# A change to a kernel

A Trainium2 kernel in raw Bass. Each change is traced through the code before it is run; then its result is given, and at the end why.

## The inputs

The reference program's inputs, by name, type and shape:

~~~text
x: float32 [8, 256, 128]
cond_8: float32 [8, 8]
L0_cond_W_base: float32 [128, 128]
L0_cond_b_base: float32 [128]
L0_cond_As: float32 [8, 16, 128]
L0_cond_Bs: float32 [8, 128, 16]
L0_ffn_ln1_w: float32 [128]
L0_ffn_ln1_b: float32 [128]
L0_ffn_ln2_w: float32 [128]
L0_ffn_ln2_b: float32 [128]
L0_ffn_smha_sim: float32 [128, 8]
L0_ffn_smha_gates: float32 [8]
L0_ffn_q_proj: float32 [8, 128, 128]
L0_ffn_k_proj: float32 [8, 128, 128]
L0_ffn_v_proj: float32 [8, 128, 128]
L0_ffn_o_proj: float32 [8, 128, 128]
L0_ffn_moe_sim: float32 [128, 8]
L0_ffn_moe_gates: float32 [8]
L0_ffn_w1: float32 [8, 128, 128]
L0_ffn_w2: float32 [8, 128, 128]
L1_cond_W_up: float32 [8, 256, 128]
L1_cond_b_up: float32 [8, 256]
L1_cond_W_gate: float32 [8, 256, 128]
L1_cond_b_gate: float32 [8, 256]
L1_cond_W_down: float32 [8, 128, 256]
L1_cond_b_down: float32 [8, 128]
L1_ffn_wg: float32 [128, 16]
L1_ffn_bg: float32 [16]
L1_ffn_w1: float32 [16, 128, 32]
L1_ffn_b1: float32 [16, 32]
L1_ffn_w2: float32 [16, 32, 128]
L1_ffn_b2: float32 [16, 128]
L1_ffn_gamma: float32 [128]
L1_ffn_beta: float32 [128]
L2_cond_skill_gate: float32 [8, 128, 512]
L2_cond_skill_up: float32 [8, 128, 512]
L2_cond_skill_down: float32 [8, 512, 128]
L2_cond_shared_gate: float32 [128, 512]
L2_cond_shared_up: float32 [128, 512]
L2_cond_shared_down: float32 [512, 128]
L2_ffn_phi_w: float32 [2048, 128]
L2_ffn_phi_b: float32 [2048]
L2_ffn_expert_w: float32 [64, 128, 128]
L2_ffn_expert_b: float32 [64, 128]
L3_cond_weight: float32 [8, 128, 128]
L3_cond_mask: float32 [128, 128]
L3_cond_bias: float32 [128]
L3_ffn_Wq: float32 [128, 128]
L3_ffn_Wk_c: float32 [128, 32]
L3_ffn_Wv_c: float32 [128, 32]
L3_ffn_Wk: float32 [32, 128]
L3_ffn_Wv: float32 [32, 128]
L3_ffn_Wo: float32 [128, 128]
L3_ffn_W_shared_in: float32 [128, 512]
L3_ffn_W_shared_out: float32 [256, 128]
L3_ffn_W1_shared: float32 [128, 512]
L3_ffn_W2_experts: float32 [8, 256, 128]
L3_ffn_Wg_gate: float32 [128, 2]
L3_ffn_We_gate: float32 [128, 8]
L3_ffn_group_bias: float32 [2]
L3_ffn_expert_bias: float32 [8]
L3_ffn_norm1_w: float32 [128]
L3_ffn_norm2_w: float32 [128]
~~~

## The kernel

This version passes the check below. Parts that the changes do not touch are left out, as marked.

~~~python
import numpy as np
import concourse.bass as bass
from concourse import mybir
from contextlib import ExitStack
F32 = mybir.dt.float32
BF16 = mybir.dt.bfloat16
U32 = mybir.dt.uint32
I32 = mybir.dt.int32
ALU = mybir.AluOpType
ACT = mybir.ActivationFunctionType
X = mybir.AxisListType.X
P = 128
T = 256
K = 2
NB = 8
U = 2
NI = NB // U
E = 8
EPS = 1e-5
RMS_EPS = 1e-6
NEG = -1e30
HEADS, DH = 16, 8
AVM = 64 + 8
STACK = 9 * DH
DC = 32
HALF = 1024
NSLOT = 64
PSLOT = 32
ST = 16
SCALE0 = float(1.0 / np.sqrt(np.float32(P)))
SCALE3 = float(1.0 / np.sqrt(np.float32(DH)))
CONSTS = {}
def _constants():
    cols = []
    def put(name, a):
        a = np.asarray(a, np.float32)
        full = np.zeros((P, a.shape[1]), np.float32)
        full[:a.shape[0]] = a
        at = sum(c.shape[1] for c in cols)
        CONSTS[name] = (at, at + a.shape[1], a.shape[0])
        cols.append(full)
    k = np.arange(P)
    put("ident", np.eye(P))
    put("ones", np.ones((P, P)))
    put("causal", np.concatenate([np.where(k[None] <= k[:, None], 0, NEG), np.zeros((P, P)),
                                  np.where(k[None] <= k[:, None], 0, NEG)], 1))
    put("samep", (k[:, None] % PSLOT == k[None] % PSLOT))
    pair = np.arange(0, DH, 2, dtype=np.float32) / np.float32(DH)
    inv = (np.float32(1.0) / np.float32(10000.0) ** pair).astype(np.float32)
    ang = np.arange(T, dtype=np.float32)[:, None] * inv[None]
    d = k % DH
    put("cos", np.cos(ang)[:, d // 2].T)
    put("sin", np.sin(ang)[:, d // 2].T * np.where(d % 2 == 0, -1, 1)[:, None])
    put("headg", (k[:, None] % 32 // DH == np.arange(4)[None]))
    put("selR", (k[:, None] % 32 == 2 * (k[:, None] // 32) + np.arange(2 * P)[None] // P))
    c8 = np.arange(8 * P)[None]
    put("selM", (k[:, None] % 32 == 16 * (c8 // (4 * P)) + 4 * (c8 % (4 * P) // P) + c8 % P // 32))
    put("selD", (np.arange(64)[:, None] % 32 == np.arange(HALF)[None] // PSLOT))
    put("selP", (np.arange(64)[:, None] % PSLOT == k[None] % PSLOT))
    put("selG", ((k[:, None] % 32 < 8) & (k[:, None] % 4 == np.arange(4 * P)[None] // P)))
    put("ones3", np.ones((3, P)))
    put("later", np.tril(np.ones((3, 2)), -1))
    return np.concatenate(cols, 1)
_CONST_ARRAY = _constants()
NF32 = CONSTS["selM"][0]
NBF = CONSTS["ones3"][1] - NF32
ORDER_A = {
# ... lines 68 to 87 left out
    GTR1.5 AF0.7 LX.4 EX.6 VC.6 PTC.6 GX0.7 GTR0.7 SI0.5 RW0.7 RW1.7 SI1.5 QKC.7 DN.5 AF1.6 EX.7 LX.5 GX1.6 VC.7
    PTC.7 GU0.6 GU1.6 GTR1.6 AF1.7 SI0.6 GU0.7 GX1.7 SI1.6 GTR1.7 GU1.7 DN.6 LX.6 SI0.7 SI1.7 DN.7 LX.7""",
    "DVE": """
    LN0.0 NH0.0 GA0.0 GB0.0 GE0.0 LN0.1 S8A0.0 NH0.1 S8A1.0 GA0.1 MXA.0 GB0.1 GE0.1 S8B0.0 S8B1.0 S8A0.1 LN0.2
    S8A1.1 NH0.2 LN1.0 NH1.0 MXA.1 GA1.0 GB1.0 GA0.2 GE1.0 S8B0.1 GB0.2 S8B1.1 S8M0.0 GE0.2 S8M1.0 LN1.1 NH1.1
    X1.0 LN0.3 HM0.0 GA1.1 S8A0.2 NH0.3 S8A1.2 HM1.0 GB1.1 GE1.1 GA0.3 LA.0 GB0.3 MXA.2 S8M0.1 GE0.3 S8M1.1 L1.0
    S8B0.2 S8B1.2 X1.1 S8A0.3 S8A1.3 LN1.2 HM0.1 NH1.2 HM1.1 LN0.4 MXA.3 GA1.2 NH0.4 LA.1 GB1.2 L1.1 GE1.2 GA0.4
# ... lines 95 to 99 left out
    S8B1.7 S8M0.6 S8M1.6 LN1.7 NH1.7 X1.6 GA1.7 HM0.6 GB1.7 GE1.7 HM1.6 S8M0.7 LA.6 S8M1.7 L1.6 X1.7 HM0.7 HM1.7
    LA.7 L1.7""",
    "POOL": """
    RA0.0 RG0.0 RA0.1 RG0.1 PH.0 RA0.2 RA1.0 RG1.0 RG0.2 PX.0 RA1.1 RA0.3 RG1.1 RG0.3 RA1.2 RA0.4 RG1.2 RG0.4
    RA1.3 RG1.3 RA0.5 RG0.5 RA0.6 RA1.4 RG1.4 RG0.6 RA1.5 RG1.5 RA0.7 RG0.7 RA1.6 RG1.6 RA1.7 RG1.7""",
}
ORDER_BD = {
# ... lines 107 to 208 left out
class Signals:
    def __init__(self, sem):
        self.stores_left = sem("stores_left")
        self.setup_loaded = sem("setup_loaded")
        self.w0_loaded = sem("w0_loaded")
        self.consts_loaded = sem("consts_loaded")
        self.cond_diff = sem("cond_diff")
        self.consts_bf = sem("consts_bf")
        self.setup_ready = sem("setup_ready")
        self.setup_mm = sem("setup_mm")
        self.weff_ready = sem("weff_ready")
        self.sim_ready = sem("sim_ready")
        self.sig_exp = sem("sig_exp")
        self.route_cond_ready = sem("route_cond_ready")
        self.inputs0 = sem("inputs0")
        self.inputs1 = sem("inputs1")
        self.second0 = sem("second0")
        self.second1 = sem("second1")
# ... lines 227 to 267 left out
        self.l1_exp = sem("l1_exp")
        self.route_ready = sem("route_ready")
        self.route_T = sem("route_T")
        self.route_copied = sem("route_copied")
        self.mask_ready = sem("mask_ready")
        self.b_loaded = sem("b_loaded")
        self.phib_ready = sem("phib_ready")
# ... lines 275 to 365 left out
def build(nc, A, out):
    with ExitStack() as ctx:
        def sb(name, shape, dt=F32):
            return ctx.enter_context(nc.sbuf_tensor(name, shape, dt))
        def per_stream(name, shape, dt=F32):
            return [sb(f"{name}{u}", shape, dt) for u in range(U)]
        PS = [ctx.enter_context(nc.psum_tensor(f"ps{u}", [P, 4, 512], F32)) for u in range(U)]
        PF = [PS[u][:, :, :].rearrange("p b c -> p (b c)") for u in range(U)]
        cst = sb("cst", [P, NF32])
        cbf = sb("cbf", [P, NBF], BF16)
        cpart = sb("cpart", [P, 2])
        condc = sb("condc", [P, NB, E])
        def con(name):
            a, b, rows = CONSTS[name]
            if a >= NF32:
                return cbf[0:rows, a - NF32:b - NF32]
            return cst[0:rows, a:b]
        ident, identb = con("ident"), sb("identb", [P, P], BF16)
        ones = con("ones")
        cos, sin = con("cos"), con("sin")
        arena_words = 35382
        arena = sb("arena", [P, arena_words])
        cbf_f32 = arena[:, arena_words - NBF:arena_words]
        def region(first=0):
            at = [first]
            def take(shape, dt=F32):
                n = int(np.prod(shape[1:]))
                words = n if dt != BF16 else (n + 1) // 2
                v = arena[0:shape[0], at[0]:at[0] + words]
                at[0] += words
                assert at[0] <= arena_words, at[0]
                if dt != F32:
                    v = v.bitcast(dt)
                if len(shape) == 3:
                    v = v.rearrange("p (a b) -> p a b", a=shape[1])
                if len(shape) == 4:
                    v = v.rearrange("p (a b c) -> p a b c", a=shape[1], b=shape[2])
                return v
            return take
        cond = sb("cond", [P, NB, E])
        top = sb("top", [P, NB, 8])
        idx = sb("idx", [P, NB, 8], U32)
        sumb = sb("sumb", [P, NB])
        wsel = sb("wsel", [P, NB, 2])
        x2R, uR = sb("x2R", [P, NB, T]), sb("uR", [P, NB, T])
        mcR = sb("mcR", [67, NB, T], BF16)
        neg16 = sb("half_neg", [P, 8])[:, :]
# ... lines 413 to 427 left out
        ascat, bscat, wbaseT = ta([P, P]), ta([P, P]), ta([P, P])
        bbase = ta([P, P])
        w16 = ta([P, NB])
        bsw = ta([P, NB, P])
        weff = ta([P, NB, P])
        lnp = ta([P, 4])
        sims = [ta([P, E]) for _ in range(2)]
        simsq = ta([P, 2, E])
        simn, simt = ta([P, 2 * E]), ta([P, 2 * E])
        gsig = [ta([P, E]) for _ in range(2)]
        wg1, bg1 = ta([P, 16]), ta([P, 16])
        EXPW = 3 * T + 5
        wexp = [ta([P, EXPW]) for _ in range(U)]
        hsT = [yT[0][:, :, :], yT[1][:, :, :], ta([P, K, P])]
        def gate_pairs(shape):
            return [[ta(shape) for _ in range(U)] for _ in range(2)]
# ... lines 444 to 463 left out
        rs = [ta([P, K]) for _ in range(U)]
        xacc = sb("xacc", [P, ST, P])
        wb3 = sb("wb3", [P, NB, P])
        tb = region()
        w3y = tb([P, NB, P])
        phiC = tb([P, 2 * HALF])
        l1w1, l1w2 = tb([P, 4, P]), tb([P, 4, P])
# ... lines 471 to 475 left out
        HID_AT = NB * P + 2 * HALF + 8 * P + 4 + 2 * P + 2 + 12 * P + HALF
# ... lines 477 to 483 left out
        phib_d = nc.dram_tensor("phib_scratch", (3, 2 * HALF), BF16).ap()
# ... lines 485 to 529 left out
        EBB_AT = HID_AT + 10 * 2048 + 2048 + 2048 + 8 * P + 2 * P + 11 * ST + P
# ... lines 531 to 554 left out
        s = Signals(lambda name: ctx.enter_context(nc.semaphore(name)))
        out_stored = [s.out_stored0, s.out_stored1]
        second = [s.second0, s.second1]
        def at(b, n=1, k=0):
            return n * b + k + 1
        def loaded(b, dmas):
            return 16 * NI + 16 * dmas * (b // 2 + 1)
        def walk(order, step):
            for word in order.split():
                name, b = word.split(".")
                step(name, int(b))
        def nth(engine, steps, word):
            words = ORDER_A[engine].split()
            return sum(w.split(".")[0] in steps.split() for w in words[:words.index(word) + 1])
        setup_loads = []
        def arriving(dst, name):
            setup_loads.append((dst, A[name]))
        w0_loads = [(w0[n], "L0_" + k) for n, k in (("q", "q_proj"), ("k", "k_proj"), ("v", "v_proj"), ("o", "o_proj"),
                                                    ("w1", "w1"), ("w2", "w2"))]
        arriving(cst[:, :], "consts_f")
        for dst, n in ((ascat, "As"), (bscat, "Bs"), (wbaseT, "W_baseT"), (bbase, "b_base"), (w16, "cond16"),
                       (lnp, "ln"), (sims[0], "smha_sim"), (sims[1], "moe_sim"), (gsig[0], "smha_gates"),
                       (gsig[1], "moe_gates"), (wg1, "wg1"), (bg1, "bg1"), (cond[:, :, :], "cond_bc"),
                       (condc[:, :, :], "cond_bc")):
            arriving(dst, n)
        b_loads = [(l1w1, "l1w1"), (l1w2, "l1w2"), (l1b1, "l1b1"), (l1b2, "l1b2"), (l1g, "l1g"), (shw, "shared"),
                   (phiC, "phiC"), (phib, "phib"), (w3raw[:, :, :], "w3"), (mask3[:, :], "mask3")]
        c_loads = [(ebb, "expert_b")]
        d_loads = [(b3c, "bias3"), (wq, "Wq"), (wqs, "Wqs"), (wk, "Wk"),
                   (wks, "Wks"), (wkcT, "Wk_cT"), (wvcT, "Wv_cT"), (wv, "Wv"), (wo3, "Wo"), (wsi, "W_si"), (w1s, "W1_s"),
                   (wso, "W_so"), (w2e, "W2_e"), (wge, "Wge"), (bge, "bge"), (n1w, "n1w"), (n2w, "n2w")]
        block = ctx.enter_context(nc.Block())
        @block.sync
        def _(sp):
            for dst, src in setup_loads:
                sp.dma_start(dst, src).then_inc(s.setup_loaded, 16)
            sp.dma_start(x2R[:, 0, :], A["x"][0]).then_inc(s.inputs0, 16)
            for b in range(1, NB):
                sp.dma_start(x2R[:, b, :], A["x"][b]).then_inc(s.inputs1, 16)
            for dst, src in w0_loads:
                sp.dma_start(dst, A[src]).then_inc(s.w0_loaded, 16)
            for dst, n in b_loads:
                sp.dma_start(dst, A[n]).then_inc(s.b_loaded, 16)
            sp.wait_ge(s.route_cond_ready, 1)
            def step_a(n, b):
                u = b % 2
                if n == "LE":
                    e = sp.value_load(idx[0:1, b, 0:1], min_val=0, max_val=E - 1)
                    if b >= 2:
                        sp.wait_ge(s.y1_ready, at(b - 2))
                    sp.dma_start(wexp[u], A["l1_experts"][e]).then_inc(second[u], 16)
            walk(ORDER_A["SP"], step_a)
            sp.wait_ge(s.a_done, 1)
            def step_b(n, b):
                u = b % 2
                if n == "LOAD":
                    chosen = [sp.value_load(idx[0:1, b, m:m + 1], min_val=0, max_val=E - 1) for m in range(2)]
                    if b >= 2:
                        sp.wait_ge(s.uC_mm, at(b - 2))
                    for m in range(2):
                        sp.dma_start(skw[u][:, m], A["skills"][chosen[m]]).then_inc(second[u], 16)
                if n in ("EWA", "EWB"):
                    h = ("EWA", "EWB").index(n)
                    sp.wait_ge(s.z_mm, at(4 * h + 3))
                    sp.dma_start(ew_c[h], A["expert_w"][h]).then_inc(s.ew_loaded, 16)
                if n == "EBD":
                    sp.wait_ge(s.xt_added, 4 * NB)
                    sp.wait_ge(s.mcT_ready, NB)
                    sp.wait_ge(s.selp_loaded, 16)
                    for dst, n in c_loads:
                        sp.dma_start(dst, A[n]).then_inc(s.c_loaded, 16)
                    for dst, n in d_loads:
                        sp.dma_start(dst, A[n]).then_inc(s.d_loaded, 16)
            def step_d(n, b):
                u = b % 2
                if n == "ST":
                    sp.wait_ge(s.out_ready, at(b))
                    sp.dma_start(out[b], xC[u][:, :]).then_inc(out_stored[u], 16)
            def step_bd(n, b):
                step_b(n, b)
                step_d(n, b)
            walk(ORDER_BD["SP"], step_bd)
            for u in range(2):
                sp.wait_ge(out_stored[u], 16 * NI)
            sp.sem_inc(s.stores_left, 1)
        @block.tensor
        def _(pe):
            mm, tr = nc.tensor.matmul, nc.tensor.transpose
            all_setup = 16 * len(setup_loads)
            pe.wait_ge(s.setup_loaded, all_setup)
            pe.wait_ge(s.setup_ready, 1)
            for h in range(2):
                last = mm(PF[0][:, h * 512:(h + 1) * 512], ascat,
                          bsw[:, 4 * h:4 * h + 4, :].rearrange("p b o -> p (b o)"), start=True, stop=True)
            last.then_inc(s.setup_mm, 1)
            pe.wait_ge(s.setup_ready, 2)
            mm(PF[1][:, 0:2 * E], ones, simsq.rearrange("p a e -> p (a e)"), start=True, stop=True).then_inc(s.setup_mm, 1)
            pe.wait_ge(s.weff_ready, 1)
            pe.wait_ge(s.sim_ready, 1)
            pe.wait_ge(s.consts_bf, 1)
            wide, narrow = PS[0], PS[1]
            front, back, mid, tail = (narrow[:, j, :] for j in range(4))
            def step_a(n, b):
                u = b % 2
                if n == "COND":
                    if b == 0:
                        pe.wait_ge(s.inputs0, 16)
                    else:
                        pe.wait_ge(s.inputs1, 16 * (NB - 1))
                        pe.wait_ge(s.gateT_ready, nth("ACT", "GTR0 GTR1", f"GTR0.{b - 1}"))
                    for k in range(K):
                        last = mm(front[:, k * P:(k + 1) * P], x2R[:, b, k * P:(k + 1) * P], weff[:, b, :], start=True, stop=True)
                    last.then_inc(s.cond0_mm, 1)
                for g in range(2):
                    bank = (front, back)[g]
                    if n == f"NT{g}":
                        pe.wait_ge(s.nT_ready, nth("DVE", "NH0 NH1", f"NH{g}.{b}"))
                        for k in range(K):
                            last = tr(bank[:, T + k * P:T + (k + 1) * P], nhT[g][u][:, k, :], ident)
                        last.then_inc(s.nT_T, 1)
                    if n == f"LOG{g}":
                        pe.wait_ge(s.nC_ready, nth("ACT", "AF0 AF1", f"AF{g}.{b}"))
                        for k in range(K):
                            mm(bank[:, k * 16:k * 16 + E], nrm[g][u][:, k * P:(k + 1) * P], sims[g], start=True, stop=True)
                        pe.wait_ge(s.sq_ready, nth("ACT", "AF0 AF1", f"AF{g}.{b}"))
# ... lines 680 to 683 left out
                    if n == f"GTR{g}":
                        pe.wait_ge(s.gate_ready, nth("DVE", "GE0 GE1", f"GE{g}.{b}"))
                        for k in range(K):
                            last = tr(bank[:, T + k * P:T + (k + 1) * P], gate4[g][u][:, k].rearrange("p c r -> p (c r)"), ident)
# ... lines 688 to 698 left out
                        last.then_inc(s.gate_bc, 1)
                if n == "QK":
                    if b == 0:
                        pe.wait_ge(s.w0_loaded, 16 * len(w0_loads))
                    else:
                        pe.wait_ge(s.attn_scaled, at(b - 1, 2, 1))
                    for j, w in enumerate(("q", "k")):
# ... lines 706 to 710 left out
                if n == "VT":
                    pe.wait_ge(s.scaled0, at(b, 2, 1))
                    if b == 0:
                        pe.wait_ge(s.w0_loaded, 16 * len(w0_loads))
                    if b >= 2:
                        pe.wait_ge(s.l1_diff, at(b - 2))
                    for k in range(K):
# ... lines 718 to 733 left out
                    mm(mid[:, 0:T], vT[u][:, 0, :], attT[u][:, 0:T], start=True, stop=False)
                    mm(mid[:, P:T], vT[u][:, 1, :], attT[u][:, T:3 * P], start=False, stop=True).then_inc(s.attn_mm, 1)
                if n == "O1":
                    if b > 0:
                        pe.wait_ge(s.gateT_ready, nth("ACT", "GTR0 GTR1", f"GTR1.{b - 1}"))
                    for k in range(K):
                        for e in range(E):
# ... lines 741 to 789 left out
                    last.then_inc(s.l1_logit_mm, 1)
            walk(ORDER_A["PE"], step_a)
            pe.wait_ge(s.b_loaded, 16 * len(b_loads))
            pe.wait_ge(s.a_done, 1)
            for b in range(NB):
                if b == 3:
                    pe.wait_ge(s.route_ready, 1)
# ... lines 797 to 1127 left out
            def step_bd(n, b):
                step_b(n, b)
                step_d(n, b)
            walk(ORDER_BD["PE"], step_bd)
        @block.scalar
        def _(act):
            av = nc.scalar.activation
            act.dma_start(cbf_f32, A["consts_b"]).then_inc(s.consts_loaded, 16)
            act.dma_start(cpart[:, :], A["consts_p"]).then_inc(s.consts_loaded, 16)
            act.wait_ge(s.consts_loaded, 32)
            av(cbf[:, :], cbf_f32, ACT.Copy)
            act.wait_ge(s.setup_loaded, 16 * len(setup_loads))
            av(identb[:, :], ident, ACT.Copy).then_inc(s.consts_bf, 1)
            for g in range(2):
                last = av(gsig[g], gsig[g], ACT.Exp, scale=-1.0)
            last.then_inc(s.sig_exp, 1)
            act.wait_ge(s.cond_diff, 1)
            av(cond[:, :, :], cond[:, :, :], ACT.Exp)
            av(wsel[:, :, :], wsel[:, :, :], ACT.Exp).then_inc(s.sig_exp, 1)
            act.drain()
            wide, narrow = PS[0], PS[1]
            front, back, mid, tail = (narrow[:, j, :] for j in range(4))
            def step_a(n, b):
                u = b % 2
                for g in range(2):
                    bank = (front, back)[g]
                    if n == f"AF{g}":
# ... lines 1155 to 1161 left out
                        av(nrm[g][u][:, :], bank[:, T:2 * T], ACT.Identity, scale=lnp[:, 2 * g:2 * g + 1],
                           bias=lnp[:, 2 * g + 1:2 * g + 2])
                        act.drain().then_inc(s.nC_ready, 1)
                        av(nsq[g][u][:, :], nrm[g][u][:, :], ACT.Square).then_inc(s.sq_ready, 1)
                    if n == f"GX{g}":
                        act.wait_ge(s.gdiff, nth("DVE", "GB0 GB1", f"GB{g}.{b}"))
                        av(gd[g][u], gd[g][u], ACT.Exp).then_inc(s.gexp, 1)
                    if n == f"GTR{g}":
                        act.wait_ge(s.gate_T, nth("PE", "GTR0 GTR1", f"GTR{g}.{b}"))
                        if b > 0:
                            act.wait_ge(s.gate_bc, nth("PE", "SPR0 SPR1", f"SPR{g}.{b - 1}"))
                        av(gateR[g], bank[:, T:2 * T], ACT.Copy).then_inc(s.gateT_ready, 1)
                for h in range(2):
                    if n == f"RW{h}":
# ... lines 1176 to 1178 left out
                        av(rwB[u][:, 4 * h:4 * h + 4, :].rearrange("p e t -> p (e t)"),
                           wide[:, 2 * h:2 * h + 2, :].rearrange("p c t -> p (c t)"), ACT.Copy).then_inc(s.gateB_ready, 1)
                    if n == f"GU{h}":
                        act.wait_ge(s.moe_hid, at(b, 2, h))
# ... lines 1183 to 1275 left out
            def step_d(n, b):
# ... lines 1277 to 1313 left out
                if n in ("AV0", "AV1"):
                    gp = int(n[2])
                    act.wait_ge(s.attn_mm, NB + at(b, 2, gp))
                    av(avS[:, 2 * gp:2 * gp + 2, :].rearrange("p g t -> p (g t)"), low[:, 2, :],
                       ACT.Copy).then_inc(s.av_read, 1)
                if n == "SAT":
                    act.wait_ge(s.sa_T, at(b))
                    av(saC[:, :], low[:, 2, 0:T], ACT.Copy).then_inc(s.saC_ready, 1)
                if n == "SQ1":
                    act.wait_ge(s.o_mm, NB + at(b))
# ... lines 1324 to 1326 left out
                if n == "X5T":
                    act.wait_ge(s.x5_T, at(b))
                    if b > 0:
                        act.wait_ge(s.ff_mm, at(b - 1, 4, 3))
                    av(x5C[:, :], low[:, 2, 0:T], ACT.Copy).then_inc(s.x5C_ready, 1)
                if n == "G3":
                    act.wait_ge(s.gdiff, 2 * NB + at(b))
                    av(gsm, gsm, ACT.Exp).then_inc(s.gexp, 1)
                for q in range(4):
                    if n == f"FF{q}":
# ... lines 1337 to 1343 left out
            def step_bd(n, b):
                step_b(n, b)
                step_d(n, b)
            walk(ORDER_BD["ACT"], step_bd)
        @block.vector
        def _(dve):
            V = nc.vector
            dr = dve.drain
            def rsqrt(y, v, t):
                dr()
                V.tensor_scalar(t.bitcast(I32), v.bitcast(I32), 1, None, ALU.logical_shift_right)
                dr()
                V.tensor_scalar(y.bitcast(I32), t.bitcast(I32), -1.0, float(0x5F3759DF), ALU.mult, ALU.add)
                V.tensor_scalar(v, v, -0.5, None, ALU.mult)
                for _ in range(3):
                    dr()
                    V.tensor_tensor(t, y, y, ALU.mult)
                    dr()
                    V.tensor_tensor(t, t, v, ALU.mult)
                    dr()
                    V.scalar_tensor_tensor(y, t, 1.5, y, ALU.add, ALU.mult)
                dr()
            dve.wait_ge(s.setup_loaded, 16 * len(setup_loads))
            for b in range(NB):
                last = V.tensor_scalar(bsw[:, b, :], bscat, w16[:, b:b + 1], 2.0, ALU.mult, ALU.mult)
            last.then_inc(s.setup_ready, 1)
            for g in range(2):
                last = V.tensor_tensor(simsq[:, g, :], sims[g], sims[g], ALU.mult)
            last.then_inc(s.setup_ready, 1)
            for b in range(NB):
                V.max(top[:, b, :], cond[:, b, :])
# ... lines 1375 to 1379 left out
            V.tensor_tensor(cond[:, :, :], cond[:, :, :], top[:, :, 0:1].to_broadcast(bcE), ALU.subtract)
            V.tensor_tensor(wsel[:, :, :], top[:, :, 0:2], top[:, :, 0:1].to_broadcast([P, NB, 2]), ALU.subtract)
            dr().then_inc(s.cond_diff, 1)
            dve.wait_ge(s.sig_exp, 2)
            V.reduce_sum(sumb[:, :], cond[:, :, :], X)
            dr()
            V.reciprocal(sumb[:, :], sumb[:, :])
            dr()
            V.tensor_tensor(wsel[:, :, :], wsel[:, :, :], sumb[:, :].unsqueeze(2).to_broadcast([P, NB, 2]), ALU.mult)
            dr()
            V.reduce_sum(sumb[:, :], wsel[:, :, :], X)
            dr()
            V.reciprocal(sumb[:, :], sumb[:, :])
            dr()
            V.tensor_tensor(wsel[:, :, :], wsel[:, :, :], sumb[:, :].unsqueeze(2).to_broadcast([P, NB, 2]), ALU.mult)
            dr()
            V.tensor_scalar(top[:, :, 2:4], wsel[:, :, :], 1.0 / 12, None, ALU.mult)
            dr()
            V.scalar_tensor_tensor(wsel[:, :, :], wsel[:, :, :], 1.0 - 1.0 / 12, top[:, :, 2:4], ALU.mult, ALU.add)
            dr().then_inc(s.route_cond_ready, 1)
            for g in range(2):
                V.tensor_scalar(gsig[g], gsig[g], 1.0, None, ALU.add)
            dr()
            for g in range(2):
                V.reciprocal(gsig[g], gsig[g])
            dr()
            dve.wait_ge(s.setup_mm, 1)
            V.tensor_tensor(weff, PF[0][:, 0:1024].rearrange("p (b o) -> p b o", b=NB),
                            wbaseT.unsqueeze(1).to_broadcast([P, NB, P]), ALU.add)
            dr().then_inc(s.weff_ready, 1)
            dve.wait_ge(s.setup_mm, 2)
            V.tensor_scalar(simn, PF[1][:, 0:2 * E], 1e-24, None, ALU.max)
            rsqrt(simsq.rearrange("p a e -> p (a e)"), simn, simt)
            for g in range(2):
                V.tensor_tensor(sims[g], sims[g], simsq[:, g, :], ALU.mult)
            dr().then_inc(s.sim_ready, 1)
            wide, narrow = PS[0], PS[1]
            front, back, mid, tail = (narrow[:, j, :] for j in range(4))
            def step_a(n, b):
                u = b % 2
                hs = hsT[b % 3]
                for g in range(2):
                    bank = (front, back)[g]
                    ps = bank[:, 0:32].rearrange("p (k c) -> p k c", k=K)
                    full = [P, K, E]
# ... lines 1425 to 1445 left out
                    if n == f"NH{g}":
                        dve.wait_ge(s.zn_rstd, nth("POOL", "RA0 RA1", f"RA{g}.{b}"))
                        if b >= 2:
                            dve.wait_ge(s.nT_T, nth("PE", "NT0 NT1", f"NT{g}.{b - 2}"))
# ... lines 1450 to 1453 left out
                    if n == f"GA{g}":
                        dve.wait_ge(s.logit_mm, nth("PE", "LOG0 LOG1", f"LOG{g}.{b}"))
                        V.tensor_scalar(gss[g][u], ps[:, :, E], 1e-24, None, ALU.max).then_inc(s.ss_ready, 1)
                    if n == f"GB{g}":
                        L, D, S, m8, low0, top0 = gl_[g][u], gd[g][u], gs_[g][u], gm_[g][u], glow[g][u], gtop[g][u]
                        dve.wait_ge(s.rn_ready, nth("POOL", "RG0 RG1", f"RG{g}.{b}"))
                        for k in range(K):
                            V.scalar_tensor_tensor(L[:, k, :], ps[:, k, 0:E], grn[g][u][:, k:k + 1], gsig[g], ALU.mult, ALU.subtract)
# ... lines 1462 to 1583 left out
            dr().then_inc(s.route_ready, 1)
            dve.wait_ge(s.route_T, 1)
            V.tensor_copy(rR, PF[0][:, 0:T])
            dr().then_inc(s.route_copied, 1)
            for _ in range(T // 2 // 8):
                V.max(rm8, rR)
                dr()
# ... lines 1591 to 1597 left out
            def step_b(n, b):
# ... lines 1599 to 1622 left out
                if n == "X2":
                    dve.wait_ge(s.zn_aff, at(b))
                    V.tensor_tensor(x2R[:, b, :], x2R[:, b, :], sqC[u][:, :], ALU.add).then_inc(s.x2_ready, 1)
                for q in range(6):
                    if n == f"SU{q}":
# ... lines 1628 to 1701 left out
            def step_d(n, b):
# ... lines 1703 to 1810 left out
                for r in range(4):
                    if n == f"RM{r}":
                        k, c = r // 2, r % 2
                        dve.wait_ge(s.rt_mm, at(b, 4, r))
                        V.tensor_tensor(routed[:, k, c * 512:(c + 1) * 512].rearrange("p (d e) -> p d e", e=E),
                                        low[:, 3, :].rearrange("p (d e) -> p d e", e=E),
                                        gsc[:, k, :].unsqueeze(1).to_broadcast([P, 64, E]), ALU.mult).then_inc(s.rt_read, 1)
                if n == "RR":
                    dr()
# ... lines 1820 to 1833 left out
            def step_bd(n, b):
                step_b(n, b)
                step_d(n, b)
            walk(ORDER_BD["DVE"], step_bd)
        @block.gpsimd
        def _(pool):
            G = nc.gpsimd
            pool.wait_ge(s.setup_mm, 1)
            G.memset(neg16, -0.5)
            G.memset(gate_words, 0.0)
            pool.drain()
            def step_a(n, b):
                u = b % 2
                for g in range(2):
                    if n == f"RA{g}":
                        pool.wait_ge(s.zn_stats, nth("DVE", "LN0 LN1", f"LN{g}.{b}"))
                        G.tensor_scalar(lnva[g][u], lnmv[g][u][:, :, 1], EPS, None, ALU.add)
                        pool.drain()
                        G.tensor_tensor(lnrs[g][u], lnva[g][u], half_neg, ALU.pow).then_inc(s.zn_rstd, 1)
                    if n == f"RG{g}":
                        pool.wait_ge(s.ss_ready, nth("DVE", "GA0 GA1", f"GA{g}.{b}"))
                        G.tensor_tensor(grn[g][u], gss[g][u], half_neg, ALU.pow).then_inc(s.rn_ready, 1)
                if n == "PH":
                    pool.wait_ge(s.b_loaded, 16 * len(b_loads))
                    for j in range(3):
                        G.tensor_copy(phib_parts[:, j, :], phib)
                        pool.drain()
                        if j < 2:
                            G.tensor_tensor(phib, phib, phib_parts[:, j, :], ALU.subtract)
                            pool.drain()
                    pool.dma_start(phib_d.rearrange("j (p q) -> p j q", q=16), phib_parts[:, :, :]).then_inc(s.parts_stored, 16)
                if n == "PX":
                    pool.wait_ge(s.consts_bf, 1)
                    G.tensor_copy(selPx[0:64], con("selP").unsqueeze(1).to_broadcast([64, ST, P]))
                    pool.drain()
                    G.memset(mcR[64:67, :, :], 1.0)
                    pool.drain()
# ... lines 1871 to 1875 left out
            G.memset(xacc[:, :, :], 0.0)
            pool.drain().then_inc(s.phib_ready, 1)
            pool.wait_ge(s.parts_stored, 16)
            pool.dma_start(phib3, phib_d).then_inc(s.parts_loaded, 16)
            pool.dma_start(selPx[64:67].rearrange("k a p -> k (a p)"), phib_d).then_inc(s.selp_loaded, 16)
            def step_b(n, b):
                u = b % 2
                if n == "RSZ":
                    pool.wait_ge(s.zn_stats, 2 * NB + at(b))
                    G.tensor_scalar(varz[u], mv[u][:, :, 1], EPS, None, ALU.add)
                    pool.drain()
                    G.tensor_tensor(rstd[u][:, :], varz[u], half_neg, ALU.pow).then_inc(s.zn_rstd, 1)
                for h in range(2):
                    half = slice(8 * h, 8 * h + 8)
                    if n == f"JR{h}":
                        pool.wait_ge(s.xn_pre, h + 1)
                        G.tensor_scalar(var16[:, half], mv16[:, half, 1], EPS, None, ALU.add)
                        pool.drain()
                        G.tensor_tensor(rstd16[:, half], var16[:, half], neg16, ALU.pow).then_inc(s.yr_ready, 1)
                batches = [P, NB, P]
                if n == "W":
# ... lines 1897 to 1942 left out
            def step_bd(n, b):
                step_b(n, b)
                step_d(n, b)
            walk(ORDER_BD["POOL"], step_bd)
def _lay(a, *shape):
    return np.ascontiguousarray(a.reshape(*shape))
def kernel(**kw):
# ... lines 1950 to 1975 left out
    ca = _CONST_ARRAY
    A_np = {
        "x": v["x"].transpose(0, 2, 1),
        "L0_q_proj": mid(f["ffn_q_proj"]), "L0_k_proj": mid(f["ffn_k_proj"]), "L0_v_proj": mid(f["ffn_v_proj"]),
        "L0_o_proj": mid(f["ffn_o_proj"]), "L0_w1": mid(f["ffn_w1"]), "L0_w2": mid(f["ffn_w2"]),
        "consts_f": ca[:, :NF32], "consts_b": ca[:, NF32:NF32 + NBF], "consts_p": ca[:, NF32 + NBF:],
        "As": f["cond_As"].reshape(P, P), "Bs": f["cond_Bs"].transpose(0, 2, 1).reshape(P, P),
        "W_baseT": f["cond_W_base"].T, "b_base": rows(f["cond_b_base"]),
        "cond16": np.repeat(v["cond_8"].T, 16, axis=0),
# ... lines 1985 to 2008 left out
    A = {n: nc.dram_tensor("in_" + n, a.shape, F32, kind="ExternalInput").ap() for n, a in A_np.items()}
    out = nc.dram_tensor("out", (NB, P, T), F32, kind="ExternalOutput").ap()
# ... lines 2011 to 2014 left out
~~~

## The check

Each version is built for the chip and then run in the instruction-level simulator with its race detector on. The run must end, and the outputs must be finite and agree with the reference within bounds. A version can fail by a data race, a semaphore race, a deadlock, NaN or inf, wrong values, a read of memory that it has not written, or a refusal by the build. The simulator fills memory that was never written with NaN and refuses most reads of bytes that still belong to an earlier tile.

## Change 1, to the kernel above

~~~diff
--- before.py
+++ after.py
@@ -59,7 +59,6 @@
     put("selP", (np.arange(64)[:, None] % PSLOT == k[None] % PSLOT))
     put("selG", ((k[:, None] % 32 < 8) & (k[:, None] % 4 == np.arange(4 * P)[None] // P)))
     put("ones3", np.ones((3, P)))
-    put("later", np.tril(np.ones((3, 2)), -1))
     return np.concatenate(cols, 1)
 _CONST_ARRAY = _constants()
 NF32 = CONSTS["selM"][0]
@@ -88,7 +87,7 @@
     GTR1.5 AF0.7 LX.4 EX.6 VC.6 PTC.6 GX0.7 GTR0.7 SI0.5 RW0.7 RW1.7 SI1.5 QKC.7 DN.5 AF1.6 EX.7 LX.5 GX1.6 VC.7
     PTC.7 GU0.6 GU1.6 GTR1.6 AF1.7 SI0.6 GU0.7 GX1.7 SI1.6 GTR1.7 GU1.7 DN.6 LX.6 SI0.7 SI1.7 DN.7 LX.7""",
     "DVE": """
-    LN0.0 NH0.0 GA0.0 GB0.0 GE0.0 LN0.1 S8A0.0 NH0.1 S8A1.0 GA0.1 MXA.0 GB0.1 GE0.1 S8B0.0 S8B1.0 S8A0.1 LN0.2
+    LN0.0 NH0.0 GA0.0 CR.0 GB0.0 GE0.0 LN0.1 S8A0.0 NH0.1 S8A1.0 GA0.1 MXA.0 GB0.1 GE0.1 S8B0.0 S8B1.0 S8A0.1 LN0.2
     S8A1.1 NH0.2 LN1.0 NH1.0 MXA.1 GA1.0 GB1.0 GA0.2 GE1.0 S8B0.1 GB0.2 S8B1.1 S8M0.0 GE0.2 S8M1.0 LN1.1 NH1.1
     X1.0 LN0.3 HM0.0 GA1.1 S8A0.2 NH0.3 S8A1.2 HM1.0 GB1.1 GE1.1 GA0.3 LA.0 GB0.3 MXA.2 S8M0.1 GE0.3 S8M1.1 L1.0
     S8B0.2 S8B1.2 X1.1 S8A0.3 S8A1.3 LN1.2 HM0.1 NH1.2 HM1.1 LN0.4 MXA.3 GA1.2 NH0.4 LA.1 GB1.2 L1.1 GE1.2 GA0.4
@@ -100,7 +99,7 @@
     S8B1.7 S8M0.6 S8M1.6 LN1.7 NH1.7 X1.6 GA1.7 HM0.6 GB1.7 GE1.7 HM1.6 S8M0.7 LA.6 S8M1.7 L1.6 X1.7 HM0.7 HM1.7
     LA.7 L1.7""",
     "POOL": """
-    RA0.0 RG0.0 RA0.1 RG0.1 PH.0 RA0.2 RA1.0 RG1.0 RG0.2 PX.0 RA1.1 RA0.3 RG1.1 RG0.3 RA1.2 RA0.4 RG1.2 RG0.4
+    RA0.0 RG0.0 RA0.1 RG0.1 RA0.2 RA1.0 RG1.0 RG0.2 PH.0 RA1.1 CB.0 RA0.3 RG1.1 PX.0 RG0.3 RA1.2 RA0.4 RG1.2 RG0.4
     RA1.3 RG1.3 RA0.5 RG0.5 RA0.6 RA1.4 RG1.4 RG0.6 RA1.5 RG1.5 RA0.7 RG0.7 RA1.6 RG1.6 RA1.7 RG1.7""",
 }
 ORDER_BD = {
@@ -209,7 +208,10 @@
 class Signals:
     def __init__(self, sem):
         self.stores_left = sem("stores_left")
+        self.first_loaded = sem("first_loaded")
         self.setup_loaded = sem("setup_loaded")
+        self.qkv_loaded = sem("qkv_loaded")
+        self.sim_root = sem("sim_root")
         self.w0_loaded = sem("w0_loaded")
         self.consts_loaded = sem("consts_loaded")
         self.cond_diff = sem("cond_diff")
@@ -220,7 +222,6 @@
         self.sim_ready = sem("sim_ready")
         self.sig_exp = sem("sig_exp")
         self.route_cond_ready = sem("route_cond_ready")
-        self.inputs0 = sem("inputs0")
         self.inputs1 = sem("inputs1")
         self.second0 = sem("second0")
         self.second1 = sem("second1")
@@ -268,7 +269,6 @@
         self.l1_exp = sem("l1_exp")
         self.route_ready = sem("route_ready")
         self.route_T = sem("route_T")
-        self.route_copied = sem("route_copied")
         self.mask_ready = sem("mask_ready")
         self.b_loaded = sem("b_loaded")
         self.phib_ready = sem("phib_ready")
@@ -373,7 +373,6 @@
         PF = [PS[u][:, :, :].rearrange("p b c -> p (b c)") for u in range(U)]
         cst = sb("cst", [P, NF32])
         cbf = sb("cbf", [P, NBF], BF16)
-        cpart = sb("cpart", [P, 2])
         condc = sb("condc", [P, NB, E])
         def con(name):
             a, b, rows = CONSTS[name]
@@ -385,7 +384,6 @@
         cos, sin = con("cos"), con("sin")
         arena_words = 35382
         arena = sb("arena", [P, arena_words])
-        cbf_f32 = arena[:, arena_words - NBF:arena_words]
         def region(first=0):
             at = [first]
             def take(shape, dt=F32):
@@ -464,6 +462,7 @@
         rs = [ta([P, K]) for _ in range(U)]
         xacc = sb("xacc", [P, ST, P])
         wb3 = sb("wb3", [P, NB, P])
+        cbf_f32 = [xacc[:, :, :].rearrange("p s d -> p (s d)"), wb3[:, :, :].rearrange("p b d -> p (b d)")[:, 0:NBF - 2048]]
         tb = region()
         w3y = tb([P, NB, P])
         phiC = tb([P, 2 * HALF])
@@ -572,11 +571,13 @@
         w0_loads = [(w0[n], "L0_" + k) for n, k in (("q", "q_proj"), ("k", "k_proj"), ("v", "v_proj"), ("o", "o_proj"),
                                                     ("w1", "w1"), ("w2", "w2"))]
         arriving(cst[:, :], "consts_f")
-        for dst, n in ((ascat, "As"), (bscat, "Bs"), (wbaseT, "W_baseT"), (bbase, "b_base"), (w16, "cond16"),
-                       (lnp, "ln"), (sims[0], "smha_sim"), (sims[1], "moe_sim"), (gsig[0], "smha_gates"),
-                       (gsig[1], "moe_gates"), (wg1, "wg1"), (bg1, "bg1"), (cond[:, :, :], "cond_bc"),
+        first_loads = [(w16, A["cond16"]), (bscat, A["Bs"]), (ascat, A["As"]), (cond[:, :, :], A["cond_bc"]),
+                       (wbaseT, A["W_baseT"]), (x2R[:, 0, :], A["x"][0])]
+        for dst, n in ((lnp, "ln"), (sims[0], "smha_sim"), (sims[1], "moe_sim"), (gsig[0], "smha_gates"),
+                       (gsig[1], "moe_gates"), (wg1, "wg1"), (bg1, "bg1"), (bbase, "b_base"),
                        (condc[:, :, :], "cond_bc")):
             arriving(dst, n)
+        setup_loads.append((x2R[:, 1, :], A["x"][1]))
         b_loads = [(l1w1, "l1w1"), (l1w2, "l1w2"), (l1b1, "l1b1"), (l1b2, "l1b2"), (l1g, "l1g"), (shw, "shared"),
                    (phiC, "phiC"), (phib, "phib"), (w3raw[:, :, :], "w3"), (mask3[:, :], "mask3")]
         c_loads = [(ebb, "expert_b")]
@@ -586,13 +587,18 @@
         block = ctx.enter_context(nc.Block())
         @block.sync
         def _(sp):
+            for dst, src in first_loads:
+                sp.dma_start(dst, src).then_inc(s.first_loaded, 16)
             for dst, src in setup_loads:
                 sp.dma_start(dst, src).then_inc(s.setup_loaded, 16)
-            sp.dma_start(x2R[:, 0, :], A["x"][0]).then_inc(s.inputs0, 16)
-            for b in range(1, NB):
+            for dst, src in w0_loads[0:3]:
+                sp.dma_start(dst, A[src]).then_inc(s.qkv_loaded, 16)
+            for b in range(2, NB):
                 sp.dma_start(x2R[:, b, :], A["x"][b]).then_inc(s.inputs1, 16)
-            for dst, src in w0_loads:
+            for dst, src in w0_loads[3:6]:
                 sp.dma_start(dst, A[src]).then_inc(s.w0_loaded, 16)
+            sp.dma_start(cbf_f32[0], A["consts_b"][:, 0:2048]).then_inc(s.consts_loaded, 16)
+            sp.dma_start(cbf_f32[1], A["consts_b"][:, 2048:NBF]).then_inc(s.consts_loaded, 16)
             for dst, n in b_loads:
                 sp.dma_start(dst, A[n]).then_inc(s.b_loaded, 16)
             sp.wait_ge(s.route_cond_ready, 1)
@@ -641,26 +647,24 @@
         def _(pe):
             mm, tr = nc.tensor.matmul, nc.tensor.transpose
             all_setup = 16 * len(setup_loads)
-            pe.wait_ge(s.setup_loaded, all_setup)
+            pe.wait_ge(s.first_loaded, 16 * len(first_loads))
             pe.wait_ge(s.setup_ready, 1)
             for h in range(2):
                 last = mm(PF[0][:, h * 512:(h + 1) * 512], ascat,
                           bsw[:, 4 * h:4 * h + 4, :].rearrange("p b o -> p (b o)"), start=True, stop=True)
             last.then_inc(s.setup_mm, 1)
+            pe.wait_ge(s.setup_loaded, all_setup)
             pe.wait_ge(s.setup_ready, 2)
-            mm(PF[1][:, 0:2 * E], ones, simsq.rearrange("p a e -> p (a e)"), start=True, stop=True).then_inc(s.setup_mm, 1)
+            mm(PF[0][:, 1536:1536 + 2 * E], ones, simsq.rearrange("p a e -> p (a e)"), start=True, stop=True).then_inc(s.setup_mm, 1)
             pe.wait_ge(s.weff_ready, 1)
-            pe.wait_ge(s.sim_ready, 1)
-            pe.wait_ge(s.consts_bf, 1)
             wide, narrow = PS[0], PS[1]
             front, back, mid, tail = (narrow[:, j, :] for j in range(4))
             def step_a(n, b):
                 u = b % 2
                 if n == "COND":
-                    if b == 0:
-                        pe.wait_ge(s.inputs0, 16)
-                    else:
-                        pe.wait_ge(s.inputs1, 16 * (NB - 1))
+                    if b > 0:
+                        if b > 1:
+                            pe.wait_ge(s.inputs1, 16 * (NB - 2))
                         pe.wait_ge(s.gateT_ready, nth("ACT", "GTR0 GTR1", f"GTR0.{b - 1}"))
                     for k in range(K):
                         last = mm(front[:, k * P:(k + 1) * P], x2R[:, b, k * P:(k + 1) * P], weff[:, b, :], start=True, stop=True)
@@ -673,6 +677,8 @@
                             last = tr(bank[:, T + k * P:T + (k + 1) * P], nhT[g][u][:, k, :], ident)
                         last.then_inc(s.nT_T, 1)
                     if n == f"LOG{g}":
+                        if b == 0:
+                            pe.wait_ge(s.sim_ready, 1)
                         pe.wait_ge(s.nC_ready, nth("ACT", "AF0 AF1", f"AF{g}.{b}"))
                         for k in range(K):
                             mm(bank[:, k * 16:k * 16 + E], nrm[g][u][:, k * P:(k + 1) * P], sims[g], start=True, stop=True)
@@ -699,7 +705,7 @@
                         last.then_inc(s.gate_bc, 1)
                 if n == "QK":
                     if b == 0:
-                        pe.wait_ge(s.w0_loaded, 16 * len(w0_loads))
+                        pe.wait_ge(s.qkv_loaded, 48)
                     else:
                         pe.wait_ge(s.attn_scaled, at(b - 1, 2, 1))
                     for j, w in enumerate(("q", "k")):
@@ -711,7 +717,7 @@
                 if n == "VT":
                     pe.wait_ge(s.scaled0, at(b, 2, 1))
                     if b == 0:
-                        pe.wait_ge(s.w0_loaded, 16 * len(w0_loads))
+                        pe.wait_ge(s.qkv_loaded, 48)
                     if b >= 2:
                         pe.wait_ge(s.l1_diff, at(b - 2))
                     for k in range(K):
@@ -734,6 +740,8 @@
                     mm(mid[:, 0:T], vT[u][:, 0, :], attT[u][:, 0:T], start=True, stop=False)
                     mm(mid[:, P:T], vT[u][:, 1, :], attT[u][:, T:3 * P], start=False, stop=True).then_inc(s.attn_mm, 1)
                 if n == "O1":
+                    if b == 0:
+                        pe.wait_ge(s.w0_loaded, 48)
                     if b > 0:
                         pe.wait_ge(s.gateT_ready, nth("ACT", "GTR0 GTR1", f"GTR1.{b - 1}"))
                     for k in range(K):
@@ -790,6 +798,7 @@
                     last.then_inc(s.l1_logit_mm, 1)
             walk(ORDER_A["PE"], step_a)
             pe.wait_ge(s.b_loaded, 16 * len(b_loads))
+            pe.wait_ge(s.consts_bf, 2)
             pe.wait_ge(s.a_done, 1)
             for b in range(NB):
                 if b == 3:
@@ -1132,18 +1141,14 @@
         @block.scalar
         def _(act):
             av = nc.scalar.activation
-            act.dma_start(cbf_f32, A["consts_b"]).then_inc(s.consts_loaded, 16)
-            act.dma_start(cpart[:, :], A["consts_p"]).then_inc(s.consts_loaded, 16)
-            act.wait_ge(s.consts_loaded, 32)
-            av(cbf[:, :], cbf_f32, ACT.Copy)
+            act.wait_ge(s.cond_diff, 1)
+            av(cond[:, :, :], cond[:, :, :], ACT.Exp)
+            av(wsel[:, :, :], wsel[:, :, :], ACT.Exp).then_inc(s.sig_exp, 1)
             act.wait_ge(s.setup_loaded, 16 * len(setup_loads))
-            av(identb[:, :], ident, ACT.Copy).then_inc(s.consts_bf, 1)
             for g in range(2):
                 last = av(gsig[g], gsig[g], ACT.Exp, scale=-1.0)
             last.then_inc(s.sig_exp, 1)
-            act.wait_ge(s.cond_diff, 1)
-            av(cond[:, :, :], cond[:, :, :], ACT.Exp)
-            av(wsel[:, :, :], wsel[:, :, :], ACT.Exp).then_inc(s.sig_exp, 1)
+            av(identb[:, :], ident, ACT.Copy).then_inc(s.consts_bf, 1)
             act.drain()
             wide, narrow = PS[0], PS[1]
             front, back, mid, tail = (narrow[:, j, :] for j in range(4))
@@ -1349,26 +1354,9 @@
         def _(dve):
             V = nc.vector
             dr = dve.drain
-            def rsqrt(y, v, t):
-                dr()
-                V.tensor_scalar(t.bitcast(I32), v.bitcast(I32), 1, None, ALU.logical_shift_right)
-                dr()
-                V.tensor_scalar(y.bitcast(I32), t.bitcast(I32), -1.0, float(0x5F3759DF), ALU.mult, ALU.add)
-                V.tensor_scalar(v, v, -0.5, None, ALU.mult)
-                for _ in range(3):
-                    dr()
-                    V.tensor_tensor(t, y, y, ALU.mult)
-                    dr()
-                    V.tensor_tensor(t, t, v, ALU.mult)
-                    dr()
-                    V.scalar_tensor_tensor(y, t, 1.5, y, ALU.add, ALU.mult)
-                dr()
-            dve.wait_ge(s.setup_loaded, 16 * len(setup_loads))
+            dve.wait_ge(s.first_loaded, 16 * len(first_loads))
             for b in range(NB):
                 last = V.tensor_scalar(bsw[:, b, :], bscat, w16[:, b:b + 1], 2.0, ALU.mult, ALU.mult)
-            last.then_inc(s.setup_ready, 1)
-            for g in range(2):
-                last = V.tensor_tensor(simsq[:, g, :], sims[g], sims[g], ALU.mult)
             last.then_inc(s.setup_ready, 1)
             for b in range(NB):
                 V.max(top[:, b, :], cond[:, b, :])
@@ -1380,44 +1368,49 @@
             V.tensor_tensor(cond[:, :, :], cond[:, :, :], top[:, :, 0:1].to_broadcast(bcE), ALU.subtract)
             V.tensor_tensor(wsel[:, :, :], top[:, :, 0:2], top[:, :, 0:1].to_broadcast([P, NB, 2]), ALU.subtract)
             dr().then_inc(s.cond_diff, 1)
+            dve.wait_ge(s.setup_loaded, 16 * len(setup_loads))
+            for g in range(2):
+                last = V.tensor_tensor(simsq[:, g, :], sims[g], sims[g], ALU.mult)
+            last.then_inc(s.setup_ready, 1)
+            dve.wait_ge(s.setup_mm, 1)
+            V.tensor_tensor(weff, PF[0][:, 0:1024].rearrange("p (b o) -> p b o", b=NB),
+                            wbaseT.unsqueeze(1).to_broadcast([P, NB, P]), ALU.add).then_inc(s.weff_ready, 1)
+            dve.wait_ge(s.setup_mm, 2)
+            V.tensor_scalar(simn, PF[0][:, 1536:1536 + 2 * E], 1e-24, None, ALU.max).then_inc(s.setup_ready, 1)
             dve.wait_ge(s.sig_exp, 2)
-            V.reduce_sum(sumb[:, :], cond[:, :, :], X)
-            dr()
-            V.reciprocal(sumb[:, :], sumb[:, :])
-            dr()
-            V.tensor_tensor(wsel[:, :, :], wsel[:, :, :], sumb[:, :].unsqueeze(2).to_broadcast([P, NB, 2]), ALU.mult)
-            dr()
-            V.reduce_sum(sumb[:, :], wsel[:, :, :], X)
-            dr()
-            V.reciprocal(sumb[:, :], sumb[:, :])
-            dr()
-            V.tensor_tensor(wsel[:, :, :], wsel[:, :, :], sumb[:, :].unsqueeze(2).to_broadcast([P, NB, 2]), ALU.mult)
-            dr()
-            V.tensor_scalar(top[:, :, 2:4], wsel[:, :, :], 1.0 / 12, None, ALU.mult)
-            dr()
-            V.scalar_tensor_tensor(wsel[:, :, :], wsel[:, :, :], 1.0 - 1.0 / 12, top[:, :, 2:4], ALU.mult, ALU.add)
-            dr().then_inc(s.route_cond_ready, 1)
             for g in range(2):
                 V.tensor_scalar(gsig[g], gsig[g], 1.0, None, ALU.add)
             dr()
             for g in range(2):
                 V.reciprocal(gsig[g], gsig[g])
+            dve.wait_ge(s.sim_root, 1)
+            for g in range(2):
+                last = V.tensor_tensor(sims[g], sims[g], simsq[:, g, :], ALU.mult)
+            last.then_inc(s.sim_ready, 1)
             dr()
-            dve.wait_ge(s.setup_mm, 1)
-            V.tensor_tensor(weff, PF[0][:, 0:1024].rearrange("p (b o) -> p b o", b=NB),
-                            wbaseT.unsqueeze(1).to_broadcast([P, NB, P]), ALU.add)
-            dr().then_inc(s.weff_ready, 1)
-            dve.wait_ge(s.setup_mm, 2)
-            V.tensor_scalar(simn, PF[1][:, 0:2 * E], 1e-24, None, ALU.max)
-            rsqrt(simsq.rearrange("p a e -> p (a e)"), simn, simt)
-            for g in range(2):
-                V.tensor_tensor(sims[g], sims[g], simsq[:, g, :], ALU.mult)
-            dr().then_inc(s.sim_ready, 1)
             wide, narrow = PS[0], PS[1]
             front, back, mid, tail = (narrow[:, j, :] for j in range(4))
             def step_a(n, b):
                 u = b % 2
                 hs = hsT[b % 3]
+                if n == "CR":
+                    dve.wait_ge(s.sig_exp, 1)
+                    V.reduce_sum(sumb[:, :], cond[:, :, :], X)
+                    dr()
+                    V.reciprocal(sumb[:, :], sumb[:, :])
+                    dr()
+                    V.tensor_tensor(wsel[:, :, :], wsel[:, :, :], sumb[:, :].unsqueeze(2).to_broadcast([P, NB, 2]), ALU.mult)
+                    dr()
+                    V.reduce_sum(sumb[:, :], wsel[:, :, :], X)
+                    dr()
+                    V.reciprocal(sumb[:, :], sumb[:, :])
+                    dr()
+                    V.tensor_tensor(wsel[:, :, :], wsel[:, :, :], sumb[:, :].unsqueeze(2).to_broadcast([P, NB, 2]), ALU.mult)
+                    dr()
+                    V.tensor_scalar(top[:, :, 2:4], wsel[:, :, :], 1.0 / 12, None, ALU.mult)
+                    dr()
+                    V.scalar_tensor_tensor(wsel[:, :, :], wsel[:, :, :], 1.0 - 1.0 / 12, top[:, :, 2:4], ALU.mult, ALU.add)
+                    dr().then_inc(s.route_cond_ready, 1)
                 for g in range(2):
                     bank = (front, back)[g]
                     ps = bank[:, 0:32].rearrange("p (k c) -> p k c", k=K)
@@ -1584,7 +1577,7 @@
             dr().then_inc(s.route_ready, 1)
             dve.wait_ge(s.route_T, 1)
             V.tensor_copy(rR, PF[0][:, 0:T])
-            dr().then_inc(s.route_copied, 1)
+            dr()
             for _ in range(T // 2 // 8):
                 V.max(rm8, rR)
                 dr()
@@ -1842,6 +1835,10 @@
             G.memset(neg16, -0.5)
             G.memset(gate_words, 0.0)
             pool.drain()
+            pool.wait_ge(s.setup_ready, 3)
+            for g in range(2):
+                last = G.tensor_tensor(simsq[:, g, :], simn[:, g * E:(g + 1) * E], neg16, ALU.pow)
+            last.then_inc(s.sim_root, 1)
             def step_a(n, b):
                 u = b % 2
                 for g in range(2):
@@ -1862,8 +1859,13 @@
                             G.tensor_tensor(phib, phib, phib_parts[:, j, :], ALU.subtract)
                             pool.drain()
                     pool.dma_start(phib_d.rearrange("j (p q) -> p j q", q=16), phib_parts[:, :, :]).then_inc(s.parts_stored, 16)
+                if n == "CB":
+                    pool.wait_ge(s.consts_loaded, 32)
+                    G.tensor_copy(cbf[:, 0:2048], cbf_f32[0])
+                    pool.drain()
+                    G.tensor_copy(cbf[:, 2048:NBF], cbf_f32[1])
+                    pool.drain().then_inc(s.consts_bf, 1)
                 if n == "PX":
-                    pool.wait_ge(s.consts_bf, 1)
                     G.tensor_copy(selPx[0:64], con("selP").unsqueeze(1).to_broadcast([64, ST, P]))
                     pool.drain()
                     G.memset(mcR[64:67, :, :], 1.0)
@@ -1978,7 +1980,7 @@
         "x": v["x"].transpose(0, 2, 1),
         "L0_q_proj": mid(f["ffn_q_proj"]), "L0_k_proj": mid(f["ffn_k_proj"]), "L0_v_proj": mid(f["ffn_v_proj"]),
         "L0_o_proj": mid(f["ffn_o_proj"]), "L0_w1": mid(f["ffn_w1"]), "L0_w2": mid(f["ffn_w2"]),
-        "consts_f": ca[:, :NF32], "consts_b": ca[:, NF32:NF32 + NBF], "consts_p": ca[:, NF32 + NBF:],
+        "consts_f": ca[:, :NF32], "consts_b": ca[:, NF32:NF32 + NBF],
         "As": f["cond_As"].reshape(P, P), "Bs": f["cond_Bs"].transpose(0, 2, 1).reshape(P, P),
         "W_baseT": f["cond_W_base"].T, "b_base": rows(f["cond_b_base"]),
         "cond16": np.repeat(v["cond_8"].T, 16, axis=0),
~~~

### Trace

1. The hunks in order.
 - Constant `later` goes.
 - DVE order gains `CR.0` after `GA0.0`. POOL moves `PH.0` and `PX.0` later and gains `CB.0`.
 - Signals: plus `first_loaded`, `qkv_loaded`, `sim_root`; minus `inputs0`, `route_copied`.
 - `cpart` goes. `cbf_f32` becomes two views, over `xacc` and over the front of `wb3`.
 - Loads split into `first_loads`, `setup_loads` (with x[1]), qkv, x[2..7], the rest of w0, and consts_b in two parts.
 - PE: new setup waits; the norm matmul moves to `PF[0][:, 1536:1552]`; `sim_ready` goes to LOG, `w0_loaded` to O1, `consts_bf` 2 to after phase A.
 - ACT: the cast of cbf goes; the exps are reordered.
 - DVE: `rsqrt` goes; setup is reordered; the routing chain becomes `CR`.
 - POOL: pow for simsq; step `CB`; PX loses its wait. Input `consts_p` goes.

2. Constant sizes. selM 1024, selD 1024, selP 128, selG 512, ones3 128 give NBF = 2816, and `later` lay past that. `xacc` holds 16*128 = 2048 words. The second view is 768 of the 1024 words of `wb3`. The DRAM slices `[:, 0:2048]` and `[:, 2048:NBF]` have the same widths, so the shapes fit. SBUF shrinks by `cpart`. No printed line still names `cpart`, `later`, `inputs0` or `route_copied`.

3. `first_loaded`. Six loads: w16, bscat, ascat, cond, wbaseT, x[0], so 96. DVE waits for 96, then reads bscat and w16 for `bsw` and cond for `V.max`. PE waits for 96 before reading ascat. weff needs wbaseT, which is among the six. Each wait is for the full total, so no partial count is trusted.
 Does DVE read anything else before `dve.wait_ge(s.setup_loaded, ...)`? Lines 1375 to 1379 lie there and are left out. `condc` is still on `setup_loaded`; if those lines read `condc`, nothing would order it. No printed line there reads `condc`. This stays an open risk.

4. `setup_loaded`. consts_f, nine small tensors and x[1] make 11, or 176. The append runs before the block, and every user computes `16 * len(setup_loads)`. PE evaluates it at the block too. Agreed.

5. x loads. COND.0 is covered by first_loaded. COND.1 reads `x2R[:, 1]`, covered by PE's earlier setup wait for 176. COND.2 waits `inputs1` for 96 and SP issues b = 2..7, six loads, 96. COND.7 waits for the same 96. No printed line waits for 112.

6. `setup_ready` and `setup_mm`. DVE increments setup_ready at bsw (1), at simsq (2) and at simn (3); only DVE does so, and in order. PE: wait 1, two matmuls into banks 0 and 1 of PS0, setup_mm 1; wait 2, norm matmul, setup_mm 2. DVE waits setup_mm 1 for weff, then 2 for simn. POOL waits setup_mm 1, then setup_ready 3.
 A cycle? Reaching 3 needs setup_mm 2, which needs setup_ready 2, issued by DVE before it waits on either matmul. POOL then gives sim_root, which DVE awaits after its sig_exp wait. sig_exp 2 needs cond_diff (already given) and the setup loads. Every chain ends in a DMA that no wait holds back.

7. PSUM. While DVE reads PS0 banks 0 and 1 for weff, PE may write column 1536, which is 3*512, bank 3. The Trainium skill's PSUM page lets different banks be accessed together. COND.0 then writes PS1 bank 0, which the norm matmul no longer uses, so dropping the early `sim_ready` wait exposes nothing there. Could PE reuse PS0 bank 3 before simn is read? Every DVE step of the walk follows simn and the `dr()` in program order, and NT0.0 waits `nT_ready` from NH0.0. A step that depends on the normalised tensor is therefore late enough. The position of QK.0 in the PE order is unseen, but its input has to come through those steps.

8. simsq. DVE writes it, PE reads it (setup_mm 2), DVE writes simn (setup_ready 3), POOL overwrites simsq with `simn[:, g * E:(g + 1) * E]` to the power `neg16`, sim_root 1, DVE multiplies sims, sim_ready 1, PE waits at LOG with b == 0. Shapes are all [P, 8]. neg16 is set to -0.5 and drained. All operands are SBUF, as POOL requires. The clamp at 1e-24 keeps the power finite, and the result is the inverse root that `rsqrt` gave. If LOG1.0 came first it would wait too, as the test is `b == 0` for either g.

9. ACT and sig_exp. The first increment now follows both the cond and wsel exps; the second follows gsig. DVE's wait for 2 guards gsig; `CR` waits for 1, already met, which guards cond and wsel. Only ACT increments, in its own order. gsig is added to, drained, inverted, and a `dr()` precedes the walk, so GB0.0 reads finished values.

10. `CR`. Between GA0.0 and GB0.0 it touches sumb, wsel and top, with a drain between every dependent pair. The final drain increments route_cond_ready, and SP waits for it before reading idx. GA0.0 needs LOG0.0, which needs sim_ready and no expert load, so SP's late wait closes no loop. `nth` filters by name, so CR changes no count.

11. POOL order. RA sequence before: 0.0, 0.1, 0.2, 1.0, 1.1, 0.3; after: identical. RG before: 0.0, 0.1, 1.0, 0.2, 1.1, 0.3; after: identical. PH waits b_loaded and CB waits consts_loaded 32; SP issues both sets before any wait of its own, so POOL cannot stall for ever.

12. Staging. Two DMAs fill the views, CB waits for both at 32, copies fp32 to bf16, drains, and increments consts_bf. `G.memset(xacc...)` comes after the POOL walk, behind CB's drain. PX.0 follows CB.0 on POOL, with a drain, and partitions 0 to 63 are the ones each core wrote itself, so the removed wait is replaced. Writers of `wb3` lie in left-out phase B lines; phase B follows `a_done`, and NH of later batches needs POOL's RA steps beyond CB.0.

13. consts_bf. ACT and POOL each add 1, and the only printed wait is for 2, the total, which no single increment can meet. Does phase A on PE need either? identb is written and drained before AF0.0, so anything behind `nC_ready` is ordered. cbf holds selM and later constants; SPR lies in left-out lines. selR, 2*(k//32) plus a half, suits the eight experts of `rwB` and is in the fp32 part. No printed phase A line reads cbf.

14. w0. q, k, v are entries 0 to 2, and 48 is awaited in QK and VT. o, w1, w2 give 48, awaited at O1.0. The MoE hidden steps depend on LN1.0, which follows the attention output, so w1 and w2 are behind O1.0 on PE.

15. Weighing. No printed line shows a fault. The riskiest new access is POOL's CB read of the staging in `xacc` and `wb3`, closed by `pool.wait_ge(s.consts_loaded, 32)` before and the drain ahead of the memset after. The residual risks are an unseen read of `condc` before setup_loaded and an unseen phase A read of cbf; either could be a data race or a read of memory not yet written. The forecast is a pass.

Verdict before the run: it passes the check (chance of passing: 77 in 100).

### Result

The version passed the check.

## Why change 1 passed

A near version failed with a data race:

~~~text
RaceCondition: Single-core race (core 0)
WRITE(arena) without proper synchronization with prior op WRITE(arena) that updates consts_loaded to 16, but this WRITE only waited on consts_loaded >= 0. The prior op is SDMA packets on HWDGE queue of SP (qSPDynamicHW) engines 0,1,2,3,4,5,6,7,8,9,10,11,12,13,14,15 (#29 on engine 0).
Prior Instruction I-81 :  SP DMACopy out=[dt.float32@arena_set+32566:[[35382, 128], [1, 2816]]] in=[dt.float32@in_consts_b_set:[[2816, 128], [1, 2816]]] queue=qSPDynamicHW mode=Copy oob_is_err=True cce_op=AluOpType.bypass single_packet=False ant_dge_precooked=True  update:S[consts_loaded]+=16
[cut]
~~~

From that version to this one:

~~~diff
--- before.py
+++ after.py
@@ -385,5 +385,4 @@
         arena_words = 35382
         arena = sb("arena", [P, arena_words])
-        cbf_f32 = arena[:, arena_words - NBF:arena_words]
         def region(first=0):
             at = [first]
@@ -464,4 +463,5 @@
         xacc = sb("xacc", [P, ST, P])
         wb3 = sb("wb3", [P, NB, P])
+        cbf_f32 = [xacc[:, :, :].rearrange("p s d -> p (s d)"), wb3[:, :, :].rearrange("p b d -> p (b d)")[:, 0:NBF - 2048]]
         tb = region()
         w3y = tb([P, NB, P])
@@ -598,5 +598,6 @@
             for dst, src in w0_loads[3:6]:
                 sp.dma_start(dst, A[src]).then_inc(s.w0_loaded, 16)
-            sp.dma_start(cbf_f32, A["consts_b"]).then_inc(s.consts_loaded, 16)
+            sp.dma_start(cbf_f32[0], A["consts_b"][:, 0:2048]).then_inc(s.consts_loaded, 16)
+            sp.dma_start(cbf_f32[1], A["consts_b"][:, 2048:NBF]).then_inc(s.consts_loaded, 16)
             for dst, n in b_loads:
                 sp.dma_start(dst, A[n]).then_inc(s.b_loaded, 16)
@@ -1860,6 +1861,8 @@
                     pool.dma_start(phib_d.rearrange("j (p q) -> p j q", q=16), phib_parts[:, :, :]).then_inc(s.parts_stored, 16)
                 if n == "CB":
-                    pool.wait_ge(s.consts_loaded, 16)
-                    G.tensor_copy(cbf[:, :], cbf_f32)
+                    pool.wait_ge(s.consts_loaded, 32)
+                    G.tensor_copy(cbf[:, 0:2048], cbf_f32[0])
+                    pool.drain()
+                    G.tensor_copy(cbf[:, 2048:NBF], cbf_f32[1])
                     pool.drain().then_inc(s.consts_bf, 1)
                 if n == "PX":
~~~

The riskiest place is the staging buffer for `consts_b`, whose load SP now issues late while the early steps of phase A need not wait for it. In the kernel before the change it was the arena tail. `act.wait_ge(s.consts_loaded, 32)`, the cast and `pe.wait_ge(s.consts_bf, 1)` before PE's phase A walk kept later arena work behind it. This change moves PE's `consts_bf` wait after that walk.

The near version kept the tail: the message shows the load at `arena_set+32566` with 2816 words, ending at 35382. Another WRITE to the arena had waited only for `consts_loaded >= 0`. The cut message does not name that write; likely it is a tile of one of the regions carved from the arena.

Here `cbf_f32` lies over `xacc` and the front of `wb3`, tensors of their own, so no arena tile can overlap it. POOL reads both after `pool.wait_ge(s.consts_loaded, 32)`, the total of the two loads, and drains. The memset of `xacc` follows on POOL after its walk. The writers of `wb3` are left out; the clean run shows them ordered.

The deciding rule is the message's: a write over a DMA's destination must be ordered after that DMA's completion; here that is a wait on `consts_loaded`, direct or through a chain.

On a chip. No chip run of this version is shown, and a pass in the simulator leaves that open.

The trace in hindsight. The forecast was right. Step 12 decided it: both views are awaited at 32, and the memset of `xacc` comes behind CB's drain. It did not say that leaving the arena is what removed the danger. One sentence of step 13 is false as written: it says that no printed phase A line reads cbf, but POOL's step `PX` copies `con("selP")`, which lies in cbf. That read does no harm, since step 12 places it behind `CB` and its drain; for PE's printed lines the sentence holds. Step 12 rested on left-out lines for the writers of `wb3`, and step 13 for any phase A reads of cbf by PE. Step 3 left open a read of `condc` before its load. The pass settles all three for the simulator: no unordered access was reported.

To carry over. When a staging load is issued later and the wait that held other work behind it moves, check every writer that shares the staging bytes, above all in a reused arena, for a path to the load's full semaphore count.
